# A change to a kernel

A Trainium2 kernel in raw Bass. Each change is traced through the code before it is run; then its result is given, and at the end why.

## The inputs

From the reference program:

~~~python
kernel_name = 'mk_decoder_preln_d2_seqx_r4_66f58d'
~~~

The reference program's inputs, by name, type and shape:

~~~text
x: float32 [8, 512, 256]
ctx_1024: float32 [8, 512, 256]
mask_BxS2_bf1: bool [8, 512]
L0_attn_q_w: float32 [256, 256]
L0_attn_q_b: float32 [256]
L0_attn_k_w: float32 [256, 256]
L0_attn_k_b: float32 [256]
L0_attn_v_w: float32 [256, 256]
L0_attn_v_b: float32 [256]
L0_attn_pk_w: float32 [256, 256]
L0_attn_pk_b: float32 [256]
L0_attn_pv_w: float32 [256, 256]
L0_attn_pv_b: float32 [256]
L0_xattn_W_q: float32 [256, 256]
L0_xattn_W_kv: float32 [256, 512]
L0_xattn_W_c: float32 [256, 256]
L0_ffn_w_gate: float32 [1024, 256]
L0_ffn_w_up: float32 [1024, 256]
L0_ffn_w_down: float32 [256, 1024]
L1_attn_W_qkv: float32 [256, 3072]
L1_attn_W_out: float32 [1024, 256]
L1_xattn_Wq: float32 [256, 256]
L1_xattn_bq: float32 [256]
L1_xattn_Wk: float32 [256, 256]
L1_xattn_bk: float32 [256]
L1_xattn_Wv: float32 [256, 256]
L1_xattn_bv: float32 [256]
L1_xattn_Wo: float32 [256, 256]
L1_xattn_bo: float32 [256]
L1_ffn_router_W: float32 [256, 8]
L1_ffn_router_b: float32 [8]
L1_ffn_W1: float32 [8, 256, 1024]
L1_ffn_b1: float32 [8, 1024]
L1_ffn_W2: float32 [8, 1024, 256]
L1_ffn_b2: float32 [8, 256]
~~~

## The kernel

This version passes the check below. Parts that the changes do not touch are left out, as marked.

~~~python
from contextlib import ExitStack
import numpy as np
import concourse.bass as bass
from concourse import mybir
F32 = mybir.dt.float32
BF16 = mybir.dt.bfloat16
F32R = mybir.dt.float32r
I32 = mybir.dt.int32
U32 = mybir.dt.uint32
U8 = mybir.dt.uint8
ALU = mybir.AluOpType
ACT = mybir.ActivationFunctionType
AX = mybir.AxisListType
P = 128
B, T, C = 8, 512, 256
NT = T // P
KC = C // P
NX = B * NT
H = 16
EPS = 1e-5
MASKED = -1e9
NEG = -1e30
class Loop:
    def __init__(self, sem, per, before=0):
        self.sem, self.per, self.before = sem, per, before
# ... lines 26 to 36 left out
class Space:
    def __init__(self, nc, ctx, name):
        self.nc, self.ctx, self.name, self.sems = nc, ctx, name, []
    def sb(self, name, shape, dt=F32):
        return self.ctx.enter_context(self.nc.sbuf_tensor(f"{self.name}_{name}", shape, dt))
    def ps(self, name, shape, dt=F32):
        return self.ctx.enter_context(self.nc.psum_tensor(f"{self.name}_{name}", shape, dt))
# ... lines 44 to 91 left out
def spread_attention(nc, name, x_mem, consts, wq_d, wk_d, wv_d, wo_d, ctx_d, rope, mask_d):
    D, R, PAIRS, GROUPS = 16, 2, H // 2, H // 4
# ... lines 94 to 97 left out
    NQK = 4
# ... lines 99 to 102 left out
    at = {}
    for b in range(B):
# ... lines 105 to 130 left out
        for m, ts in enumerate(((-14.4, -12.8), (1.6, 3.2))):
            for part, t in enumerate(ts):
                at[("v", b, m, part)] = o + t
        for c, t in enumerate((24.9, 39.2)):
            at[("back", b, c)] = o + t
# ... lines 136 to 150 stand in the diff
    last_part = {"qk": KC - 1, "v": 1, "out": 1}
    def in_order(kinds, when=lambda st: at[st]):
        return sorted((st for st in at if st[0] in kinds), key=when)
    def counted(steps):
        return {st: n + 1 for n, st in enumerate(steps)}
    def finishing(steps):
        return [st for st in steps if st[0] not in last_part or st[3] == last_part[st[0]]]
    RINGED = ("norm", "qk", "rot", "v", "turn", "back", "out", "mt")
    BY_ACT = ("norm", "qk", "v", "back", "value")
    ACT_DMA = [("stack", 0, 0, 3), ("mdma", 0, 0)]
    pe_steps = in_order(RINGED + ("max", "exact", "value"))
# ... lines 162 to 171 left out
    for n, st in enumerate(pe_steps):
        if st[0] in ("max", "exact"):
# ... lines 174 to 182 left out
    for st in pe_steps:
        if st[0] in ("max", "exact"):
            slot[st] = len(seen) % SLOTS
            reused[st] = seen[-SLOTS] if len(seen) >= SLOTS else None
            seen.append(st)
# ... lines 188 to 208 stand in the diff
            pt_slot[st], pt_freed[st] = pt_free.pop(0)
# ... lines 210 to 213 left out
    with ExitStack() as ctx:
        s = Space(nc, ctx, name)
        h_tok = x_mem[:, 0:NT, :]
        hT, cT = s.sb("hT", [P, KC, T]), s.sb("cT", [P, 2, KC, T])
        wq, wk, wv, wo = (s.sb(n, [P, KC, H * D]) for n in ("wq", "wk", "wv", "wo"))
        cos, sin, turnm = s.sb("cos", [P, T]), s.sb("sin", [P, T]), s.sb("turnm", [P, P])
        rows, rsin = s.sb("rows", [P, 2, T]), s.sb("rsin", [P, 2, T])
        parts = s.sb("parts", [P, NQK, 2, T], F32R)
        qs, ks = s.sb("qs", [P, PAIRS, T], F32R), s.sb("ks", [P, PAIRS, T], F32R)
        ones = s.sb("ones", [2, T], F32R)
        nmax = s.sb("nmax", [P, 2, 4, 2 * NT])
# ... lines 225 to 231 left out
        m8, mall, m8r = s.sb("m8", [P, B, T], U8), s.sb("mall", [P, T], BF16), s.sb("m8r", [B, T], U8)
        qmask, kmask = s.sb("qmask", [B, T], F32R), s.sb("kmask", [B, T], F32R)
        S = s.ps("S", [P, SLOTS, R, 512])
        W = s.ps("W", [P, BANKS, 512])
        s_load, s_set, s_pad, s_qmask, s_init = s.sem("load"), s.sem("set"), s.sem("pad"), s.sem("qmask"), s.sem("init")
        s_early, s_ones, s_mask, s_wv, s_stack_act, s_mrow_act = (s.sem(n) for n in ("early", "ones", "mask", "wv_in", "stack_act", "mrow_act"))
        s_wk, s_wq, s_rot, s_m8, s_lows = (s.sem(n) for n in ("wk_in", "wq_in", "rot_in", "m8_in", "lows_in"))
        s_ctx = [s.sem(f"ctx{n}") for n in range(2)]
        s_stack, s_mrow = [s.sem(f"stack{g}") for g in range(GROUPS)], [s.sem(f"mrow{g}") for g in range(GROUPS)]
        s_full, s_act, s_dve = s.sem("full"), s.sem("by_act"), s.sem("by_dve")
        s_guarded, s_maxed, s_scored, s_exped, s_valued = (s.sem(n) for n in ("guarded", "maxed", "scored", "exped", "valued"))
        s_stat, s_root, s_htok, s_high, s_mhi, s_inv = (s.sem(n) for n in ("stat", "root", "htok", "high", "mhi", "inv"))
        s_rope, s_mall = s.sem("rope"), s.sem("mall")
        NDMA, FEWER = 16 * 16, 4 * 16
        ROPE = 4
        def roped(eng, b, n, short=0):
            if (b, n) == (0, 0):
                eng.wait_ge(s_early, ROPE - short)
# ... lines 250 to 270 stand in the diff
                for e in range(2):
                    eng.dma_start(qs[64 * r + QROWS + e:64 * r + QROWS + e + 1, 2 * g:2 * g + 2, :].bitcast(F32),
                                  mrow[32 * e + 8 * r:32 * e + 8 * r + 8, g % 2, :].bitcast(F32)).then_inc(sem, 16)
        def pe_program(pe):
            def free_bank(st):
                before = emptied[st]
                if before:
                    if before[0] in BY_ACT:
                        pe.wait_ge(s_act, nth_act[before])
                    else:
                        pe.wait_ge(s_dve, nth_dve[before])
# ... lines 282 to 290 left out
            for st in pe_steps:
# ... lines 292 to 388 left out
                elif kind == "v":
# ... lines 390 to 396 left out
                                      start=(kc == 0), stop=(kc == KC - 1))
# ... lines 398 to 405 stand in the diff
                if kind == "exact":
# ... lines 407 to 416 left out
                elif kind == "mt":
                    act.wait_ge(s_full, nth_full[st])
                    if nth_mhi[st] > 1:
                        act.wait_ge(s_dve, nth_dve[("mt", b, n - 1) if n else ("mt", b - 1, GROUPS - 1)])
# ... lines 421 to 439 left out
                elif kind == "high":
                    roped(act, b, n, 1)
# ... lines 442 to 444 left out
                    act.copy(parts[:, n, 0, :], rows[:, n % 2, :]).then_inc(s_high, 1)
                elif kind == "v":
                    act.wait_ge(s_full, nth_full[st])
                    if b >= 2:
# ... lines 449 to 456 stand in the diff
                elif kind == "back":
# ... lines 458 to 461 left out
        def dve_program(dve):
            for st in dve_steps:
                kind, b, n = st[:3]
                src = W[:, bank[first_part(st)], :] if first_part(st) in bank else None
                if kind == "max":
# ... lines 467 to 470 left out
                    if b == 0 and n == 0:
                        dve.wait_ge(s_init, 1)
                    dve.wait_ge(s_guarded, nth_max[st])
                    dve.tensor_reduce(nmax[:, g % 2, 0:R, n % PER_G], S[:, slot[st], :, :], AX.X, ALU.max, negate=True).then_inc(s_maxed, 1)
                elif kind == "stat":
# ... lines 476 to 478 left out
                    if n == NT - 1:
# ... lines 480 to 491 stand in the diff
                    dve.wait_ge(s_mhi, nth_mhi[st])
# ... lines 493 to 495 left out
                    dve.scalar_tensor_tensor(out=mrow[:, n % 2, :], in0=mhi[:, :].bitcast(F32), scalar=lows[:, 0:1], in1=src[0:64, 0:P],
                                             op0=ALU.mult, op1=ALU.add).then_inc(s_dve, 1)
                elif kind == "rot":
# ... lines 499 to 504 left out
                    dve.tensor_tensor(rsin[:, n % 2, :], src, sin[:, :], ALU.mult).then_inc(s_dve, 1)
                elif kind == "cosine":
                    dve.wait_ge(s_rot, 48)
                    dve.wait_ge(s_act, nth_act[("qk", b, n, KC - 1)])
                    dve.tensor_tensor(parts[:, n, 1, :].bitcast(F32), rows[:, n % 2, :], cos[:, :], ALU.mult).then_inc(s_early, 1)
                elif kind == "rope":
                    row, low = rows[:, n % 2, :], parts[:, n, 1, :]
# ... lines 512 to 529 left out
                elif kind == "out":
                    dve.wait_ge(s_full, nth_full[st])
                    xt = x_mem[:, NT + b * NT + 2 * n:NT + b * NT + 2 * n + 2, :]
                    dve.tensor_tensor(xt, src.rearrange("p (i c) -> p i c", c=C), xt, ALU.add).then_inc(s_dve, 1)
        def pool_program(pool):
# ... lines 535 to 540 left out
            for st in pool_steps:
                kind, b, n = st[:3]
                if kind == "root":
# ... lines 544 to 548 left out
                    pool.tensor_tensor(rstd[:, :], rstd[:, :], half[:, :], ALU.pow).then_inc(s_root, 1)
                    pool.wait_ge(s_root, 4 * b + 2)
# ... lines 551 to 568 stand in the diff
                            pool.wait_ge(s_early, ROPE)
                        pool.tensor_copy(mall[:, :], m8[:, b, :]).then_inc(s_mall, 1)
                    if n % 2 == 0:
                        pool.wait_ge(s_mall, b + 1)
                        pool.tensor_tensor(row, row, mall[:, :], ALU.mult).then_inc(s_rope, 1)
                    else:
                        pool.sem_inc(s_rope, 1)
                    pool.wait_ge(s_high, nth_high[("high", b, n)])
                    if b:
                        for g in (n // 2 * 2, n // 2 * 2 + 1):
# ... lines 579 to 589 stand in the diff
            sp.wait_ge(s_init, 4)
            for r in range(R):
                sp.dma_start(ks[64 * r + QROWS:64 * r + MROWS, :, :].bitcast(F32),
                             ones[:, :].bitcast(F32).unsqueeze(1).to_broadcast([2, PAIRS, T])).then_inc(s_ones, 16)
                for stack, row in ((qs, qmask), (ks, kmask)):
                    sp.dma_start(stack[64 * r + 3 * D:64 * r + 3 * D + 1, :, :].bitcast(F32),
                                 row[0:1, :].bitcast(F32).unsqueeze(1).to_broadcast([1, PAIRS, T])).then_inc(s_mask, 16)
            for st in sp_steps:
                kind, b, n = st[:3]
                if kind == "ctx":
                    if b == 0:
                        continue
# ... lines 602 to 604 left out
                elif kind == "stack":
# ... lines 606 to 613 stand in the diff
                                     row[b:b + 1, :].bitcast(F32).unsqueeze(1).to_broadcast([1, 2, T])).then_inc(s_stack[g], 16)
                elif kind == "mdma":
                    sp.wait_ge(s_dve, nth_dve[("mt", b, n)])
# ... lines 617 to 634 left out
def window_attention(nc, name, x_mem, consts, wq_d, wk_d, wv_d, wo_d, ctx_d, rope, bias_d):
    D, R, PAIRS, GROUPS = 16, 2, H // 2, H // 4
# ... lines 637 to 641 left out
    NQK = 4
# ... lines 643 to 645 left out
    scale = float(D) ** -0.5
# ... lines 647 to 654 stand in the diff
        for i in range(NT):
            at[("stat", b, i)] = o - 35.4 + i
        at[("root", b, 0)] = o - 31.0
        at[("htok", b, 0)] = o - 29.0
        at[("norm", b, 0)] = o - 25.3
        at[("norm", b, 1)] = o - 23.2
        for n, t in zip(QK_ORDER, (-24.0, -20.0, -16.0, -12.0)):
            for part in range(KC):
                at[("qk", b, n, part)] = o + t + part + 0.5
            at[("rot", b, n)] = o + t + 2.5
# ... lines 665 to 675 left out
        for u in range(UNITS):
            at[("cover_exact", b, u)] = o + u
            at[("cover_max", b, u)] = o + u - LEAD + 0.02
            at[("exact", b, u)] = o + u + 0.04
            at[("max", b, u)] = o + u - LEAD + 0.06
        for m, t in enumerate((-13.0, -9.0)):
            for part in range(2):
                at[("v", b, m, part)] = o + t + 0.4 + 0.3 * part
        for c, t in enumerate((18.7, 26.7)):
            at[("back", b, c)] = o + t
# ... lines 686 to 700 stand in the diff
    last_part = {"qk": KC - 1, "v": 1, "out": 1}
    def in_order(kinds, when=lambda st: at[st]):
        return sorted((st for st in at if st[0] in kinds), key=when)
    def counted(steps):
        return {st: n + 1 for n, st in enumerate(steps)}
    def finishing(steps):
        return [st for st in steps if st[0] not in last_part or st[3] == last_part[st[0]]]
    RINGED = ("norm", "qk", "rot", "v", "turn", "back", "out", "mt", "fix")
    BY_ACT = ("norm", "qk", "v", "back", "value")
    ACT_DMA = [("stack", 0, 0, 3), ("mdma", 0, 0)]
    COVERS = ("cover_max", "cover_exact")
    pe_steps = in_order(RINGED + COVERS + ("max", "exact", "value"))
# ... lines 713 to 722 left out
    for n, st in enumerate(pe_steps):
        if st[0] in COVERS + ("max", "exact"):
# ... lines 725 to 733 left out
    for st in pe_steps:
        if st[0] in COVERS:
# ... lines 736 to 738 left out
            seen.append(st)
# ... lines 740 to 750 stand in the diff
    nth_high = counted([st for st in act_steps if st[0] == "high"])
    nth_mhi = counted([st for st in act_steps if st[0] == "mt"])
    nth_turn = counted([st for st in dve_steps if st[0] == "turn"])
# ... lines 754 to 760 stand in the diff
            pt_slot[st], pt_freed[st] = pt_free.pop(0)
# ... lines 762 to 766 left out
    with ExitStack() as ctx:
        s = Space(nc, ctx, name)
        h_tok = x_mem[:, 0:NT, :]
        hT, cT = s.sb("hT", [P, KC, T]), s.sb("cT", [P, 2, KC, T])
        wq, wk, wv, wo = (s.sb(n, [P, KC, H * D]) for n in ("wq", "wk", "wv", "wo"))
        cos, sin, turnm = s.sb("cos", [P, T]), s.sb("sin", [P, T]), s.sb("turnm", [P, P])
        rows, rsin = s.sb("rows", [P, 2, T]), s.sb("rsin", [P, 2, T])
        parts = s.sb("parts", [P, NQK, 2, T], F32R)
        qs, ks = s.sb("qs", [P, PAIRS, T], F32R), s.sb("ks", [P, PAIRS, T], F32R)
        ones = s.sb("ones", [2, T], F32R)
        nmax = s.sb("nmax", [P, 2, 4, 2 * NT])
        mhi, mrow, lows = s.sb("mhi", [64, P], F32R), s.sb("mrow", [64, 2, P], F32R), s.sb("lows", [64, 1])
        PT = s.sb("PT", [P, PTS, R, T])
        V = s.sb("V", [P, 2, NT, H, 2 * D])
        Oraw, O, OT = s.sb("Oraw", [P, 2, T]), s.sb("O", [P, NT, C]), s.sb("OT", [P, KC, T])
# ... lines 782 to 788 stand in the diff
        S = s.ps("S", [P, SLOTS, R, 512])
        W = s.ps("W", [P, BANKS, 512])
        s_load, s_set, s_pad, s_ones, s_init = s.sem("load"), s.sem("set"), s.sem("pad"), s.sem("ones"), s.sem("init")
        s_early, s_wv, s_stack_act, s_mrow_act = (s.sem(n) for n in ("early", "wv_in", "stack_act", "mrow_act"))
        s_wk, s_wq, s_rot, s_lows, s_bqk, s_bo = (s.sem(n) for n in ("wk_in", "wq_in", "rot_in", "lows_in", "bqk_in", "bo_in"))
        s_band, s_cast, s_bqs, s_wide, s_bias = s.sem("band_in"), s.sem("cast"), s.sem("bqs"), s.sem("wide"), s.sem("bias")
        s_ctx = [s.sem(f"ctx{n}") for n in range(2)]
        s_stack, s_mrow = [s.sem(f"stack{g}") for g in range(GROUPS)], [s.sem(f"mrow{g}") for g in range(GROUPS)]
        s_full, s_act, s_dve = s.sem("full"), s.sem("by_act"), s.sem("by_dve")
        s_guarded, s_maxed, s_scored, s_exped, s_valued = (s.sem(n) for n in ("guarded", "maxed", "scored", "exped", "valued"))
        s_stat, s_root, s_htok, s_high, s_mhi, s_inv = (s.sem(n) for n in ("stat", "root", "htok", "high", "mhi", "inv"))
        s_rope = s.sem("rope")
        NDMA, FEWER = 12 * 16, 0
        ROPE = 3
        def roped(eng, b, n, short=0):
            if (b, n) == (0, 0):
                eng.wait_ge(s_early, ROPE - short)
# ... lines 806 to 826 stand in the diff
                for e in range(2):
                    eng.dma_start(qs[64 * r + QROWS + e:64 * r + QROWS + e + 1, 2 * g:2 * g + 2, :].bitcast(F32),
                                  mrow[32 * e + 8 * r:32 * e + 8 * r + 8, g % 2, :].bitcast(F32)).then_inc(sem, 16)
        def pe_program(pe):
            def free_bank(st):
                before = emptied[st]
                if before:
                    if before[0] in BY_ACT:
                        pe.wait_ge(s_act, nth_act[before])
                    else:
                        pe.wait_ge(s_dve, nth_dve[before])
# ... lines 838 to 846 left out
            for st in pe_steps:
                kind, b, n = st[:3]
                if kind in COVERS:
                    t = unit(n)[1] + (kind == "cover_exact")
                    if st == pe_steps[0]:
                        pe.wait_ge(s_cast, 1)
                    dst = free_slot((kind[6:], b, n))
                    for r in range(R):
                        rows_r = slice(HALF * r, HALF * r + HALF)
                        for h in range(2):
                            pe.matmul(dst[HALF * h:HALF * h + HALF, r, :], ident_bf[rows_r, rows_r],
                                      band[rows_r, h, t:t + 2, :].rearrange("p i c -> p (i c)"), start=True, stop=False, skip_group_check=True)
# ... lines 859 to 971 left out
                elif kind == "v":
# ... lines 973 to 980 left out
                    if part == 1:
# ... lines 982 to 989 stand in the diff
                if kind == "exact":
# ... lines 991 to 993 left out
                    else:
                        act.wait_ge(s_cast, 1)
# ... lines 996 to 1002 left out
                elif kind == "mt":
                    act.wait_ge(s_full, nth_full[st])
                    if nth_mhi[st] > 1:
                        act.wait_ge(s_dve, nth_dve[("mt", b, n - 1) if n else ("mt", b - 1, GROUPS - 1)])
                    act.copy(mhi[:, :], src[0:64, 0:P]).then_inc(s_mhi, 1)
                elif kind == "htok":
                    act.wait_ge(s_root, 4 * (b + 1))
                    if b:
                        act.wait_ge(s_full, nth_full[("norm", b - 1, KC - 1)])
                    for i in range(NT):
                        act.activation(h_tok[:, i, :], x_mem[:, NT + b * NT + i, :], ACT.Identity, bias=shift[:, i:i + 1],
                                       scale=rstd[:, i:i + 1]).then_inc(s_htok, 1)
                elif kind == "norm":
# ... lines 1016 to 1019 left out
                elif kind == "qk":
                    act.wait_ge(s_full, nth_full[st])
                    before = ("rope", b, n - 2) if n >= 2 else ("rope", b - 1, n + 2)
# ... lines 1023 to 1029 stand in the diff
                    act.activation(rows[:, n % 2, :], src, ACT.Identity, bias=bqk[:, KC + c:KC + c + 1] if n % 2 else bqs[:, c:c + 1],
                                   scale=1.0 if n % 2 else scale).then_inc(s_act, 1)
                elif kind == "high":
                    roped(act, b, n, 1)
# ... lines 1034 to 1036 left out
                    act.copy(parts[:, n, 0, :], rows[:, n % 2, :]).then_inc(s_high, 1)
                elif kind == "v":
                    act.wait_ge(s_full, nth_full[st])
                    if b >= 2:
# ... lines 1041 to 1048 stand in the diff
                elif kind == "back":
                    act.wait_ge(s_full, nth_full[st])
# ... lines 1051 to 1053 left out
        def dve_program(dve):
            for st in dve_steps:
                kind, b, n = st[:3]
                src = W[:, bank[first_part(st)], :] if first_part(st) in bank else None
                if kind == "max":
# ... lines 1059 to 1062 left out
                    if b == 0 and n == 0:
                        dve.wait_ge(s_init, 1)
                    dve.wait_ge(s_guarded, nth_max[st])
                    p, t = unit(n)
                    n0 = p % 2 * NT + 2 * t
# ... lines 1068 to 1077 stand in the diff
                        dve.wait_ge(s_root, 4 * b)
                    dve.bn_stats(stats[:, n, :], x_mem[:, NT + b * NT + n, :]).then_inc(s_stat, 1)
                    if n == NT - 1:
# ... lines 1081 to 1091 stand in the diff
                    dve.wait_ge(s_mhi, nth_mhi[st])
# ... lines 1093 to 1095 left out
                    dve.scalar_tensor_tensor(out=mrow[:, n % 2, :], in0=mhi[:, :].bitcast(F32), scalar=lows[:, 0:1], in1=src[0:64, 0:P],
                                             op0=ALU.mult, op1=ALU.add).then_inc(s_dve, 1)
                elif kind == "rot":
# ... lines 1099 to 1104 left out
                    dve.tensor_tensor(rsin[:, n % 2, :], src, sin[:, :], ALU.mult).then_inc(s_dve, 1)
# ... lines 1106 to 1109 left out
                elif kind == "rope":
                    row, low = rows[:, n % 2, :], parts[:, n, 1, :]
# ... lines 1112 to 1134 left out
        def pool_program(pool):
# ... lines 1136 to 1141 left out
            for st in pool_steps:
# ... lines 1143 to 1154 left out
                elif kind == "bias":
                    pool.wait_ge(s_htok, NT * (b + 1))
                    pool.wait_ge(s_dve, nth_dve[("fix", 0, 0)])
                    xt = x_mem[:, NT + b * NT:NT + (b + 1) * NT, :]
                    pool.tensor_tensor(xt, xt, bo[:, :].unsqueeze(1).to_broadcast([P, NT, C]), ALU.add).then_inc(s_bias, 1)
                else:
                    row, base = rows[:, n % 2, :], ROPE * (nth_rope[st] - 1)
# ... lines 1162 to 1171 stand in the diff
                        for g in (n // 2 * 2, n // 2 * 2 + 1):
                            stacked(pool, b - 1, g)
                    pool.tensor_tensor(parts[:, n, 1, :], row, parts[:, n, 0, :].bitcast(F32), ALU.subtract).then_inc(s_rope, 1)
# ... lines 1175 to 1190 stand in the diff
                sp.dma_start(ks[HALF * r + QROWS:HALF * r + MROWS, :, :].bitcast(F32),
                             ones[:, :].bitcast(F32).unsqueeze(1).to_broadcast([2, PAIRS, T])).then_inc(s_ones, 16)
            for st in sp_steps:
                kind, b, n = st[:3]
                if kind == "ctx":
                    if b == 0:
                        continue
# ... lines 1198 to 1200 left out
                elif kind == "stack":
# ... lines 1202 to 1209 stand in the diff
        with nc.Block() as block:
# ... lines 1211 to 1226 left out
def self_attention(nc, x_mem, consts, wq_d, wk_d, wv_d, wo_d):
    D = 64
# ... lines 1229 to 1274 left out
    RINGED = ("q", "k", "v", "norm", "mt", "sum", "out")
# ... lines 1276 to 1281 left out
    for kind in ("exact", "max", "av", "sum"):
        counted[kind] = lambda k, kind=kind: k == kind
    class Pass:
        def __init__(self, which, prev=None):
# ... lines 1286 to 1297 left out
    with ExitStack() as ctx:
        s = Space(nc, ctx, "self1")
        h_tok = x_mem[:, 0:NT, :]
        wq, wk, wv = (s.sb(n, [P, KC, H * D], F32R) for n in ("wq", "wk", "wv"))
# ... lines 1302 to 1305 left out
        nmax = s.sb("nmax", [P, NT, P])
        mrow = s.sb("mrow", [P, T], F32R)
        ones_r, ones = s.sb("ones_r", [P, P], F32R), s.sb("ones", [P, D])
# ... lines 1309 to 1319 left out
        s_load, s_set, s_cast, s_low = s.sem("load"), s.sem("set"), s.sem("cast"), s.sem("low")
# ... lines 1321 to 1595 left out
    def __init__(self, s, tensor, banks, steps, drained_by, before=None):
        self.tensor, self.banks, self.steps = tensor, banks, steps
        self.before = before or self
# ... lines 1599 to 1602 left out
        for st, e in zip(steps, self.who):
# ... lines 1604 to 1619 left out
    def wait_full(self, eng, it, st, iterations=0):
        self.full.wait(eng, it, self.place[st] + 1 + iterations * self.full.per)
    def wait_drained(self, eng, it, st, iterations=0):
# ... lines 1623 to 1625 left out
BAND = LOOKBACK + P
# ... lines 1627 to 1653 left out
        bias, shift, phrase = s.sb("bias", [P, 2, BAND]), s.sb("shift", [P, BAND]), s.sb("phrase", [P, BAND])
# ... lines 1655 to 1659 left out
        pair, epair, nmax = s.sb("pair", [P, NT, 2]), s.sb("epair", [P, NT, 2]), s.sb("nmax", [P, NT])
# ... lines 1661 to 1666 left out
        S = s.ps("S", [P, NT, 512])
# ... lines 1668 to 1675 left out
        s_stat = Loop(s.sem("stat"), 2 * NT)
# ... lines 1677 to 1894 left out
INNER = 1024
# ... lines 1896 to 1915 left out
        wq = {n: s.sb("wq_" + n, [P, 2 * INNER], BF16) for n in names}
        part, mean, winv = s.sb("part", [P, 3]), s.sb("mean", [P, 3]), s.sb("winv", [P, 3])
        ones = s.sb("ones", [P, P])
# ... lines 1919 to 1942 left out
        s_stat = Loop(s.sem("stat"), 2 * NT)
# ... lines 1944 to 2201 left out
        later32, later, ones = s.sb("later32", [P, P]), s.sb("later", [P, P], BF16), s.sb("ones", [P, P], BF16)
# ... lines 2203 to 2205 left out
        row = s.sb("row", [P, NX])
# ... lines 2207 to 2375 left out
    s_turned, s_moved, s_first, s_act, s_dve, s_second, s_y = (s.sem(n) for n in ("turned", "moved", "first", "by_act", "by_dve", "second", "y"))
# ... lines 2377 to 2504 left out
def build(nc, a, outs, phases=("band", "cross0", "ffn", "self", "cross1", "moe")):
    with ExitStack() as ctx:
# ... lines 2507 to 2530 left out
        if "band" in phases:
# ... lines 2532 to 2538 left out
            self_attention(nc, x_mem, consts, a["L1_attn_W_q"], a["L1_attn_W_k"], a["L1_attn_W_v"], a["L1_attn_W_out"])
# ... lines 2540 to 2546 stand in the diff
            with nc.Block() as block:
# ... lines 2548 to 2551 left out
def rotation_tables():
    D = C // H
    f = np.float32
    d = np.arange(P) % 32 // 2
# ... lines 2556 to 2570 left out
def spread_order():
    D = C // H
# ... lines 2573 to 2604 left out
def laid_out(inputs):
# ... lines 2606 to 2618 left out
    qkv = a["L1_attn_W_qkv"].reshape(C, -1, 3)
    for n, name in enumerate("qkv"):
        m[f"L1_attn_W_{name}"] = qkv[:, :, n]
    m["L1_attn_W_out"] = a["L1_attn_W_out"]
    for n in "qkvo":
# ... lines 2624 to 2629 stand in the diff
    return {k: np.ascontiguousarray(v) for k, v in m.items()}
# ... lines 2631 to 2642 left out
~~~

## The check

Each version is built for the chip and then run in the instruction-level simulator with its race detector on. The run must end, and the outputs must be finite and agree with the reference within bounds. A version can fail by a data race, a semaphore race, a deadlock, NaN or inf, wrong values, a read of memory that it has not written, or a refusal by the build. The simulator fills memory that was never written with NaN and refuses most reads of bytes that still belong to an earlier tile.

## Change 1, to the kernel above

~~~diff
--- before.py
+++ after.py
@@ -136,15 +136,21 @@
         for m, ts in enumerate(((41.6, 42.0), (43.2, 43.25))):
             for part, t in enumerate(ts):
                 at[("out", b, m, part)] = o + t
-    start = {("htok", 0, 0): -29.2, ("norm", 0, 0): -28.0, ("norm", 0, 1): -27.9,
-             ("rot", 0, 1): -29.0, ("rope", 0, 1): -28.9, ("high", 0, 1): -27.6,
-             ("cosine", 0, 0): -27.3, ("rot", 0, 0): -27.0, ("rope", 0, 0): -26.65, ("high", 0, 0): -26.9,
-             ("rot", 0, 3): -26.4, ("rope", 0, 3): -26.0, ("high", 0, 3): -25.8,
-             ("rot", 0, 2): -25.5, ("rope", 0, 2): -25.4, ("high", 0, 2): -25.0}
-    for n, t in ((1, -30.0), (0, -27.5), (3, -27.2), (2, -26.3)):
+    start = {("root", 0, 0): -31.5, ("htok", 0, 0): -31.1, ("root", 1, 0): -31.0, ("htok", 1, 0): -28.3,
+             ("init", 0, 0): -31.4, ("cosine", 0, 0): -29.65,
+             ("rot", 0, 1): -29.5, ("rope", 0, 1): -29.6, ("high", 0, 1): -29.15,
+             ("rot", 0, 0): -29.4, ("rope", 0, 0): -29.0, ("high", 0, 0): -29.0,
+             ("rot", 0, 3): -28.2, ("rope", 0, 3): -28.0, ("high", 0, 3): -27.8,
+             ("rot", 0, 2): -27.7, ("rope", 0, 2): -27.5, ("high", 0, 2): -26.5, ("mall", 0, 0): -30.95, ("cast", 0, 0): -30.9}
+    for c in range(KC):
+        start[("norm", 0, c)] = -30.9 + 0.1 * c
+    for i in range(NT):
+        start[("stat", 0, i)] = -40.0 + i
+        start[("stat", 1, i)] = -31.2 + 0.05 * i
+    for n, t in ((1, -30.0), (0, -29.8), (3, -28.8), (2, -28.0)):
         for part in range(KC):
             start[("qk", 0, n, part)] = t + 0.1 * part
-    for m, t in enumerate((-29.5, -28.5)):
+    for m, t in enumerate((-29.2, -28.5)):
         for part in range(2):
             start[("v", 0, m, part)] = t + 0.1 * part
     at.update(start)
@@ -188,21 +194,21 @@
     def soon(st, lag):
         return min(at[st] + lag, next_use.get(st, 1e9) - 0.01)
     act_steps = in_order(("exact", "htok", "high", "mt") + BY_ACT)
-    act_steps = sorted(act_steps + ACT_DMA, key=lambda st: -26.5 if st[0] == "stack" else at[st])
+    act_steps = sorted(act_steps + ACT_DMA, key=lambda st: -28.95 if st[0] == "stack" else at[st])
     act_steps = [st for st in act_steps if st in finishing(act_steps) and (st[0] != "value" or st[3] == NT - 1)]
     dve_kinds = ("rot", "turn", "out", "mt")
     dve_steps = finishing(in_order(("max", "stat") + dve_kinds, lambda st: soon(st, 0.3) if st[0] in dve_kinds else at[st]))
-    dve_steps = sorted(dve_steps + [("cosine", 0, 0), ("rope", 0, 0)],
+    dve_steps = sorted(dve_steps + [("cosine", 0, 0), ("rope", 0, 0), ("init", 0, 0), ("cast", 0, 0)],
                        key=lambda st: soon(st, 0.3) if st[0] in dve_kinds else at[st])
     nth_act = counted([st for st in act_steps if st[0] in BY_ACT])
     nth_dve = counted([st for st in dve_steps if st[0] in dve_kinds])
     nth_high = counted([st for st in act_steps if st[0] == "high"])
     nth_mhi = counted([st for st in act_steps if st[0] == "mt"])
     nth_turn = counted([st for st in dve_steps if st[0] == "turn"])
-    pool_steps = in_order(("root", "rope"))
+    pool_steps = in_order(("root", "rope", "mall"))
     pool_steps.remove(("rope", 0, 0))
     nth_rope = counted([st for st in pool_steps if st[0] == "rope"])
-    sp_steps = [st for st in in_order(("ctx", "stack", "mdma")) if st not in ACT_DMA]
+    sp_steps = [st for st in in_order(("ctx", "stack", "mdma")) if st not in ACT_DMA + [("stack", 0, 0, 1)]]
     pt_slot, pt_freed, pt_free = {}, {}, [(n, None) for n in range(PTS)]
     for st in pe_steps:
         if st[0] == "exact":
@@ -250,21 +256,22 @@
             else:
                 eng.wait_ge(s_rope, ROPE * nth_rope[("rope", b, n)] - short)
         def stacked(eng, b, g):
-            eng.wait_ge(s_stack[g], NDMA * (b + 1) - FEWER - (3 * 16 if g == 0 else 0))
+            eng.wait_ge(s_stack[g], NDMA * (b + 1) - FEWER - (4 * 16 if g == 0 else 0))
             if b == 0 and g == 0:
-                eng.wait_ge(s_stack_act, 3 * 16)
+                eng.wait_ge(s_stack_act, 4 * 16)
         def rows_in(eng, b, g):
             if (b, g) == (0, 0):
                 eng.wait_ge(s_mrow_act, 64)
             else:
                 eng.wait_ge(s_mrow[g], 64 * (b + (g > 0)))
-        def stack_dmas(eng, st, sem):
-            g, (which, r) = st[2], ((1, 0), (1, 1), (0, 0), (0, 1))[st[3]]
+        def stack_dmas(eng, g, which, r, parts_of, sem):
             qk = g // 2 * 2 + which
             stack = (qs, ks)[which]
             pair = slice(2 * g, 2 * g + 2)
             from_ = slice(64 * (g % 2) + 32 * r, 64 * (g % 2) + 32 * r + 32)
             for j, e in enumerate((0, 0, 1) if which else (0, 1, 0)):
+                if e not in parts_of:
+                    continue
                 eng.dma_start(stack[64 * r + j * D:64 * r + (j + 1) * D, pair, :].bitcast(F32), parts[from_, qk, e, :].bitcast(F32)).then_inc(sem, 16)
         def maxima_dmas(eng, g, sem):
             for r in range(R):
@@ -398,8 +405,8 @@
                     if part == 1:
                         m.then_inc(s_full, 1)
         def act_program(act):
+            act.dma_start(wq[:, :, :], wq_d.rearrange("(k p) n -> p k n", p=P)).then_inc(s_wq, 16)
             act.dma_start(wv[:, :, :], wv_d.rearrange("(k p) n -> p k n", p=P)).then_inc(s_wv, 16)
-            act.dma_start(wq[:, :, :], wq_d.rearrange("(k p) n -> p k n", p=P)).then_inc(s_wq, 16)
             for st in act_steps:
                 kind, b, n = st[:3]
                 src = W[:, bank[first_part(st)], :] if first_part(st) in bank else None
@@ -449,8 +456,9 @@
                         act.wait_ge(s_valued, nth_value[("value", b - 2, GROUPS - 1, 2 * n + 1)])
                     act.copy(V[:, b % 2, 2 * n:2 * n + 2, :, 0:D], src.rearrange("p (i h d) -> p i h d", i=2, d=D)).then_inc(s_act, 1)
                 elif kind == "stack":
-                    roped(act, b, 0)
-                    stack_dmas(act, st, s_stack_act)
+                    act.wait_ge(s_high, nth_high[("high", b, 0)])
+                    for r in range(R):
+                        stack_dmas(act, 0, 0, r, (0,), s_stack_act)
                 elif kind == "mdma":
                     act.wait_ge(s_dve, nth_dve[("mt", b, n)])
                     maxima_dmas(act, n, s_mrow_act)
@@ -480,12 +488,13 @@
                         dve.wait_ge(s_stat, 2 * NT * b + NT)
                         for i in range(NT):
                             dve.bn_aggr(mv[:, i, :], stats[:, i, :]).then_inc(s_stat, 1)
-                        if b == 0:
-                            dve.memset(nmax[:, :, :, :], 0.0).then_inc(s_init, 1)
-                            dve.memset(ones[:, :].bitcast(F32), 1.0).then_inc(s_init, 1)
-                            dve.wait_ge(s_qmask, 16)
-                            dve.tensor_copy(qmask[:, :], m8r[:, :]).then_inc(s_init, 1)
-                            dve.tensor_scalar(kmask[:, :], m8r[:, :], -MASKED, MASKED, ALU.mult, ALU.add).then_inc(s_init, 1)
+                elif kind == "init":
+                    dve.memset(nmax[:, :, :, :], 0.0).then_inc(s_init, 1)
+                    dve.memset(ones[:, :].bitcast(F32), 1.0).then_inc(s_init, 1)
+                elif kind == "cast":
+                    dve.wait_ge(s_qmask, 16)
+                    dve.tensor_copy(qmask[:, :], m8r[:, :]).then_inc(s_init, 1)
+                    dve.tensor_scalar(kmask[:, :], m8r[:, :], -MASKED, MASKED, ALU.mult, ALU.add).then_inc(s_init, 1)
                 elif kind == "mt":
                     if b == 0 and n == 0:
                         dve.wait_ge(s_lows, 16)
@@ -551,18 +560,24 @@
                     pool.tensor_tensor(shift[:, :], mv[:, :, 0], rstd[:, :], ALU.mult).then_inc(s_root, 1)
                     pool.wait_ge(s_root, 4 * b + 3)
                     pool.tensor_tensor(shift[:, :], shift[:, :], minus[:, :], ALU.mult).then_inc(s_root, 1)
-                    if b == 0:
-                        pool.wait_ge(s_m8, 16)
-                        pool.tensor_copy(mall[:, :], m8[:, b, :]).then_inc(s_mall, 1)
+                elif kind == "mall":
+                    pool.wait_ge(s_m8, 16)
+                    pool.tensor_copy(mall[:, :], m8[:, b, :]).then_inc(s_mall, 1)
                 else:
                     row, base = rows[:, n % 2, :], ROPE * (nth_rope[st] - 1)
                     if b == 0:
                         pool.wait_ge(s_rot, 48)
                     pool.wait_ge(s_act, nth_act[("qk", b, n, KC - 1)])
-                    pool.wait_ge(s_dve, nth_dve[("rot", b, n)])
-                    pool.tensor_tensor(row, row, cos[:, :], ALU.mult).then_inc(s_rope, 1)
+                    if (b, n) == (0, 1):
+                        turned = parts[:, n, 1, :].bitcast(F32)
+                    else:
+                        turned = row
+                        pool.wait_ge(s_dve, nth_dve[("rot", b, n)])
+                    pool.tensor_tensor(turned, row, cos[:, :], ALU.mult).then_inc(s_rope, 1)
                     pool.wait_ge(s_rope, base + 1)
-                    pool.tensor_tensor(row, row, rsin[:, n % 2, :], ALU.add).then_inc(s_rope, 1)
+                    if (b, n) == (0, 1):
+                        pool.wait_ge(s_dve, nth_dve[("rot", b, n)])
+                    pool.tensor_tensor(row, turned, rsin[:, n % 2, :], ALU.add).then_inc(s_rope, 1)
                     pool.wait_ge(s_rope, base + 2)
                     if n == 0:
                         if b == 1:
@@ -579,11 +594,11 @@
                             stacked(pool, b - 1, g)
                     pool.tensor_tensor(parts[:, n, 1, :], row, parts[:, n, 0, :].bitcast(F32), ALU.subtract).then_inc(s_rope, 1)
         def sp_program(sp):
+            sp.dma_start(m8r[:, :], mask_d).then_inc(s_qmask, 16)
             sp.dma_start(wk[:, :, :], wk_d.rearrange("(k p) n -> p k n", p=P)).then_inc(s_wk, 16)
             sp.dma_start(cT[:, 0, :, :], ctx_d[0].rearrange("(k p) t -> p k t", p=P)).then_inc(s_ctx[0], 16)
             for t, d in zip((turnm, sin, cos), rope[::-1]):
                 sp.dma_start(t[:, :], d).then_inc(s_rot, 16)
-            sp.dma_start(m8r[:, :], mask_d).then_inc(s_qmask, 16)
             sp.dma_start(m8[:, :, :], mask_d.unsqueeze(0).partition_broadcast(P)).then_inc(s_m8, 16)
             sp.dma_start(lows[:, :], consts["lows_d"]).then_inc(s_lows, 16)
             sp.dma_start(wo[:, :, :], wo_d.rearrange("(k p) n -> p k n", p=P)).then_inc(s_load, 16)
@@ -606,8 +621,18 @@
                     g, (which, r) = n, ((1, 0), (1, 1), (0, 0), (0, 1))[st[3]]
                     if b and st[3] == 0:
                         sp.wait_ge(s_scored, nth_exact[("exact", b - 1, PER_G * g + PER_G - 1)])
+                    if (b, g) == (0, 0):
+                        for e in range(2):
+                            if which and e == 0:
+                                sp.wait_ge(s_high, nth_high[("high", b, which)])
+                            elif e:
+                                roped(sp, b, which)
+                            for r in range(R):
+                                if which or e:
+                                    stack_dmas(sp, g, which, r, (e,), s_stack[g])
+                        continue
                     roped(sp, b, g // 2 * 2 + which)
-                    stack_dmas(sp, st, s_stack[g])
+                    stack_dmas(sp, g, which, r, (0, 1), s_stack[g])
                     if b:
                         stack, row = ((qs, qmask), (ks, kmask))[which]
                         sp.dma_start(stack[64 * r + 3 * D:64 * r + 3 * D + 1, 2 * g:2 * g + 2, :].bitcast(F32),
@@ -647,8 +672,8 @@
     def unit(u):
         return u // PER_G * 2 + u % 2, u // 2 % 2
     at = {}
-    at[("wide", 0, 0)] = -15.0
-    at[("fix", 0, 0)] = -14.0
+    at[("wide", 0, 0)] = -7.5
+    at[("fix", 0, 0)] = -2.5
     for b in range(B):
         o = UNITS * b
         at[("ctx", b, 0)] = o - 36.0
@@ -686,15 +711,21 @@
         for m, t in enumerate((27.4, 31.4)):
             for part in range(2):
                 at[("out", b, m, part)] = o + t + 0.3 * part
-    start = {("htok", 0, 0): -29.2, ("norm", 0, 0): -28.0, ("norm", 0, 1): -27.9,
-             ("rot", 0, 1): -29.0, ("rope", 0, 1): -28.9, ("high", 0, 1): -27.6,
-             ("cosine", 0, 0): -27.3, ("rot", 0, 0): -27.0, ("rope", 0, 0): -26.65, ("high", 0, 0): -26.9,
-             ("rot", 0, 3): -26.4, ("rope", 0, 3): -26.0, ("high", 0, 3): -25.8,
-             ("rot", 0, 2): -25.5, ("rope", 0, 2): -25.4, ("high", 0, 2): -25.0}
-    for n, t in ((1, -30.0), (0, -27.5), (3, -27.2), (2, -26.3)):
+    start = {("root", 0, 0): -31.5, ("htok", 0, 0): -31.1, ("root", 1, 0): -31.0, ("htok", 1, 0): -28.3,
+             ("init", 0, 0): -31.4, ("cosine", 0, 0): -29.65,
+             ("rot", 0, 1): -29.5, ("rope", 0, 1): -29.6, ("high", 0, 1): -29.15,
+             ("rot", 0, 0): -29.4, ("rope", 0, 0): -29.0, ("high", 0, 0): -29.0,
+             ("rot", 0, 3): -28.2, ("rope", 0, 3): -28.0, ("high", 0, 3): -27.8,
+             ("rot", 0, 2): -27.7, ("rope", 0, 2): -27.5, ("high", 0, 2): -26.5, ("cast", 0, 0): -28.9, ("bias", 0, 0): 2.0}
+    for c in range(KC):
+        start[("norm", 0, c)] = -30.9 + 0.1 * c
+    for i in range(NT):
+        start[("stat", 0, i)] = -40.0 + i
+        start[("stat", 1, i)] = -31.2 + 0.05 * i
+    for n, t in ((1, -30.0), (0, -29.8), (3, -28.8), (2, -28.0)):
         for part in range(KC):
             start[("qk", 0, n, part)] = t + 0.1 * part
-    for m, t in enumerate((-29.5, -28.5)):
+    for m, t in enumerate((-29.2, -28.5)):
         for part in range(2):
             start[("v", 0, m, part)] = t + 0.1 * part
     at.update(start)
@@ -740,11 +771,11 @@
     def soon(st, lag):
         return min(at[st] + lag, next_use.get(st, 1e9) - 0.01)
     act_steps = in_order(("exact", "htok", "high", "mt") + BY_ACT)
-    act_steps = sorted(act_steps + ACT_DMA, key=lambda st: -26.5 if st[0] == "stack" else at[st])
+    act_steps = sorted(act_steps + ACT_DMA, key=lambda st: -28.95 if st[0] == "stack" else at[st])
     act_steps = [st for st in act_steps if st in finishing(act_steps) and (st[0] != "value" or st[3] == NT - 1)]
     dve_kinds = ("rot", "turn", "out", "mt", "fix")
     dve_steps = finishing(in_order(("max", "stat", "wide") + dve_kinds, lambda st: soon(st, 0.3) if st[0] in dve_kinds else at[st]))
-    dve_steps = sorted(dve_steps + [("cosine", 0, 0), ("rope", 0, 0)],
+    dve_steps = sorted(dve_steps + [("cosine", 0, 0), ("rope", 0, 0), ("init", 0, 0), ("cast", 0, 0)],
                        key=lambda st: soon(st, 0.3) if st[0] in dve_kinds else at[st])
     nth_act = counted([st for st in act_steps if st[0] in BY_ACT])
     nth_dve = counted([st for st in dve_steps if st[0] in dve_kinds])
@@ -754,7 +785,7 @@
     pool_steps = in_order(("root", "rope", "bias"))
     pool_steps.remove(("rope", 0, 0))
     nth_rope = counted([st for st in pool_steps if st[0] == "rope"])
-    sp_steps = [st for st in in_order(("ctx", "stack", "mdma")) if st not in ACT_DMA]
+    sp_steps = [st for st in in_order(("ctx", "stack", "mdma")) if st not in ACT_DMA + [("stack", 0, 0, 1)]]
     pt_slot, pt_freed, pt_free = {}, {}, [(n, None) for n in range(PTS)]
     for st in pe_steps:
         if st[0] == "exact":
@@ -782,7 +813,7 @@
         rinv = s.sb("rinv", [P, NT, 4])
         stats, mv, rstd, half, eps = s.sb("stats", [P, NT, 6]), s.sb("mv", [P, NT, 2]), s.sb("rstd", [P, NT]), s.sb("half", [P, NT]), s.sb("eps", [P, NT])
         minus, shift = s.sb("minus", [P, NT]), s.sb("shift", [P, NT])
-        bqk, bqs, bv = s.sb("bqk", [P, 2 * KC]), s.sb("bqs", [P, KC]), s.sb("bv", [P, KC])
+        bqk, bqs = s.sb("bqk", [P, 3 * KC]), s.sb("bqs", [P, KC])
         bvs, bo = s.sb("bvs", [P, KC, P]), s.sb("bo", [P, C])
         band = s.sb("band", [P, 2, 4, 2 * P], BF16)
         band32 = PT[:, 0:2, :, :].rearrange("p h r (i c) -> p h (r i) c", i=2)
@@ -806,21 +837,22 @@
             else:
                 eng.wait_ge(s_rope, ROPE * nth_rope[("rope", b, n)] - short)
         def stacked(eng, b, g):
-            eng.wait_ge(s_stack[g], NDMA * (b + 1) - FEWER - (3 * 16 if g == 0 else 0))
+            eng.wait_ge(s_stack[g], NDMA * (b + 1) - FEWER - (4 * 16 if g == 0 else 0))
             if b == 0 and g == 0:
-                eng.wait_ge(s_stack_act, 3 * 16)
+                eng.wait_ge(s_stack_act, 4 * 16)
         def rows_in(eng, b, g):
             if (b, g) == (0, 0):
                 eng.wait_ge(s_mrow_act, 64)
             else:
                 eng.wait_ge(s_mrow[g], 64 * (b + (g > 0)))
-        def stack_dmas(eng, st, sem):
-            g, (which, r) = st[2], ((1, 0), (1, 1), (0, 0), (0, 1))[st[3]]
+        def stack_dmas(eng, g, which, r, parts_of, sem):
             qk = g // 2 * 2 + which
             stack = (qs, ks)[which]
             pair = slice(2 * g, 2 * g + 2)
             from_ = slice(64 * (g % 2) + 32 * r, 64 * (g % 2) + 32 * r + 32)
             for j, e in enumerate((0, 0, 1) if which else (0, 1, 0)):
+                if e not in parts_of:
+                    continue
                 eng.dma_start(stack[64 * r + j * D:64 * r + (j + 1) * D, pair, :].bitcast(F32), parts[from_, qk, e, :].bitcast(F32)).then_inc(sem, 16)
         def maxima_dmas(eng, g, sem):
             for r in range(R):
@@ -982,8 +1014,8 @@
                         m.then_inc(s_full, 1)
         act_qk = [st for st in act_steps if st[0] == "qk"]
         def act_program(act):
+            act.dma_start(wq[:, :, :], wq_d.rearrange("(k p) n -> p k n", p=P)).then_inc(s_wq, 16)
             act.dma_start(wv[:, :, :], wv_d.rearrange("(k p) n -> p k n", p=P)).then_inc(s_wv, 16)
-            act.dma_start(wq[:, :, :], wq_d.rearrange("(k p) n -> p k n", p=P)).then_inc(s_wq, 16)
             for st in act_steps:
                 kind, b, n = st[:3]
                 src = W[:, bank[first_part(st)], :] if first_part(st) in bank else None
@@ -1023,7 +1055,7 @@
                     if before in at:
                         roped(act, *before[1:])
                     if b == 0 and st == act_qk[0]:
-                        act.wait_ge(s_bqk, 64)
+                        act.wait_ge(s_bqk, 16)
                         act.activation(bqs[:, :], bqk[:, 0:KC], ACT.Identity, scale=scale).then_inc(s_bqs, 1)
                         act.wait_ge(s_bqs, 1)
                     c = n // 2
@@ -1041,8 +1073,9 @@
                         act.wait_ge(s_valued, nth_value[("value", b - 2, GROUPS - 1, 2 * n + 1)])
                     act.copy(V[:, b % 2, 2 * n:2 * n + 2, :, 0:D], src.rearrange("p (i h d) -> p i h d", i=2, d=D)).then_inc(s_act, 1)
                 elif kind == "stack":
-                    roped(act, b, 0)
-                    stack_dmas(act, st, s_stack_act)
+                    act.wait_ge(s_high, nth_high[("high", b, 0)])
+                    for r in range(R):
+                        stack_dmas(act, 0, 0, r, (0,), s_stack_act)
                 elif kind == "mdma":
                     act.wait_ge(s_dve, nth_dve[("mt", b, n)])
                     maxima_dmas(act, n, s_mrow_act)
@@ -1068,10 +1101,11 @@
                     dve.tensor_reduce(nmax[:, g % 2, 0:R, n0:n0 + 2], S[:, slot[st], :, :].rearrange("p r (i c) -> p r i c", i=2),
                                       AX.X, ALU.max, negate=True).then_inc(s_maxed, 1)
                 elif kind == "wide":
-                    dve.wait_ge(s_bo, 48)
-                    dve.tensor_copy(bvs[:, :, :], bv[:, :].unsqueeze(2).to_broadcast([P, KC, P])).then_inc(s_wide, 1)
+                    dve.wait_ge(s_bqk, 16)
+                    dve.tensor_copy(bvs[:, :, :], bqk[:, 2 * KC:3 * KC].unsqueeze(2).to_broadcast([P, KC, P])).then_inc(s_wide, 1)
                 elif kind == "fix":
                     dve.wait_ge(s_full, nth_full[st])
+                    dve.wait_ge(s_bo, 16)
                     dve.tensor_tensor(bo[:, :], src[:, 0:C], bo[:, :], ALU.add).then_inc(s_dve, 1)
                 elif kind == "stat":
                     if b and n == 0:
@@ -1081,11 +1115,12 @@
                         dve.wait_ge(s_stat, 2 * NT * b + NT)
                         for i in range(NT):
                             dve.bn_aggr(mv[:, i, :], stats[:, i, :]).then_inc(s_stat, 1)
-                        if b == 0:
-                            dve.memset(nmax[:, :, :, :], 0.0).then_inc(s_init, 1)
-                            dve.memset(ones[:, :].bitcast(F32), 1.0).then_inc(s_init, 1)
-                            dve.wait_ge(s_band, 16)
-                            dve.tensor_copy(band[:, :, :, :], band32).then_inc(s_cast, 1)
+                elif kind == "init":
+                    dve.memset(nmax[:, :, :, :], 0.0).then_inc(s_init, 1)
+                    dve.memset(ones[:, :].bitcast(F32), 1.0).then_inc(s_init, 1)
+                elif kind == "cast":
+                    dve.wait_ge(s_band, 16)
+                    dve.tensor_copy(band[:, :, :, :], band32).then_inc(s_cast, 1)
                 elif kind == "mt":
                     if b == 0 and n == 0:
                         dve.wait_ge(s_lows, 16)
@@ -1162,10 +1197,16 @@
                     if b == 0:
                         pool.wait_ge(s_rot, 48)
                     pool.wait_ge(s_act, nth_act[("qk", b, n, KC - 1)])
-                    pool.wait_ge(s_dve, nth_dve[("rot", b, n)])
-                    pool.tensor_tensor(row, row, cos[:, :], ALU.mult).then_inc(s_rope, 1)
+                    if (b, n) == (0, 1):
+                        turned = parts[:, n, 1, :].bitcast(F32)
+                    else:
+                        turned = row
+                        pool.wait_ge(s_dve, nth_dve[("rot", b, n)])
+                    pool.tensor_tensor(turned, row, cos[:, :], ALU.mult).then_inc(s_rope, 1)
                     pool.wait_ge(s_rope, base + 1)
-                    pool.tensor_tensor(row, row, rsin[:, n % 2, :], ALU.add).then_inc(s_rope, 1)
+                    if (b, n) == (0, 1):
+                        pool.wait_ge(s_dve, nth_dve[("rot", b, n)])
+                    pool.tensor_tensor(row, turned, rsin[:, n % 2, :], ALU.add).then_inc(s_rope, 1)
                     pool.wait_ge(s_rope, base + 2)
                     pool.wait_ge(s_high, nth_high[("high", b, n)])
                     if b:
@@ -1175,16 +1216,12 @@
         def sp_program(sp):
             sp.dma_start(wk[:, :, :], wk_d.rearrange("(k p) n -> p k n", p=P)).then_inc(s_wk, 16)
             sp.dma_start(cT[:, 0, :, :], ctx_d[0].rearrange("(k p) t -> p k t", p=P)).then_inc(s_ctx[0], 16)
-            for n, d in enumerate(bias_d[:2]):
-                for c in range(KC):
-                    sp.dma_start(bqk[:, n * KC + c:n * KC + c + 1], d[c * P:(c + 1) * P].unsqueeze(1)).then_inc(s_bqk, 16)
+            sp.dma_start(bqk[:, :], bias_d[0]).then_inc(s_bqk, 16)
             for t, d in zip((turnm, sin, cos), rope[::-1]):
                 sp.dma_start(t[:, :], d).then_inc(s_rot, 16)
             sp.dma_start(band32, consts["window_band"]).then_inc(s_band, 16)
             sp.dma_start(lows[:, :], consts["lows_d"]).then_inc(s_lows, 16)
-            for c in range(KC):
-                sp.dma_start(bv[:, c:c + 1], bias_d[2][c * P:(c + 1) * P].unsqueeze(1)).then_inc(s_bo, 16)
-            sp.dma_start(bo[:, :], bias_d[3].unsqueeze(0).partition_broadcast(P)).then_inc(s_bo, 16)
+            sp.dma_start(bo[:, :], bias_d[1].unsqueeze(0).partition_broadcast(P)).then_inc(s_bo, 16)
             sp.dma_start(wo[:, :, :], wo_d.rearrange("(k p) n -> p k n", p=P)).then_inc(s_load, 16)
             sp.wait_ge(s_init, 2)
             for r in range(R):
@@ -1202,8 +1239,18 @@
                     g, (which, r) = n, ((1, 0), (1, 1), (0, 0), (0, 1))[st[3]]
                     if b and st[3] == 0:
                         sp.wait_ge(s_scored, nth_exact[("exact", b - 1, PER_G * g + PER_G - 1)])
+                    if (b, g) == (0, 0):
+                        for e in range(2):
+                            if which and e == 0:
+                                sp.wait_ge(s_high, nth_high[("high", b, which)])
+                            elif e:
+                                roped(sp, b, which)
+                            for r in range(R):
+                                if which or e:
+                                    stack_dmas(sp, g, which, r, (e,), s_stack[g])
+                        continue
                     roped(sp, b, g // 2 * 2 + which)
-                    stack_dmas(sp, st, s_stack[g])
+                    stack_dmas(sp, g, which, r, (0, 1), s_stack[g])
                 elif kind == "mdma":
                     sp.wait_ge(s_dve, nth_dve[("mt", b, n)])
                     maxima_dmas(sp, n, s_mrow[n])
@@ -2540,7 +2587,7 @@
         if "cross1" in phases:
             window_attention(nc, "cross1", x_mem, consts, a["L1_xattn_WqT"], a["L1_xattn_WkT"], a["L1_xattn_WvT"], a["L1_xattn_WoT"],
                              a["ctx_T"], (a["cos1"], a["sin1"], a["turn1"]),
-                             (a["L1_xattn_bq"], a["L1_xattn_bk"], a["L1_xattn_bv"], a["L1_xattn_bo"]))
+                             (a["L1_xattn_bqkv"], a["L1_xattn_bo"]))
         if "moe" in phases:
             mixture(nc, x_all, consts, a, outs)
         else:
@@ -2624,6 +2671,7 @@
         order = spread if n in "qk" else slice(None)
         m[f"L1_xattn_W{n}T"] = a[f"L1_xattn_W{n}"].T[:, order]
         m[f"L1_xattn_b{n}"] = a[f"L1_xattn_b{n}"][order]
+    m["L1_xattn_bqkv"] = np.concatenate([m.pop(f"L1_xattn_b{n}").reshape(KC, P) for n in "qkv"]).T
     for n in ("router_W", "router_b", "W1", "b1", "W2", "b2"):
         m[f"L1_ffn_{n}"] = a[f"L1_ffn_{n}"]
     m["L1_ffn_W1"] = m["L1_ffn_W1"].reshape(-1, KC, P, D_FF).transpose(0, 2, 1, 3)
~~~

### Trace

1. The diff, in order.
   - Both attention functions: `start` retimes root, stat, htok, norm, qk, rot, rope, high and v. It adds separate `init` and `cast` DVE steps, plus `mall` (cross0 Pool) and `bias` at 2.0 (cross1).
   - The ACT stack key becomes -28.95, and `("stack", 0, 0, 1)` leaves SP.
   - `stacked` subtracts 4*16, and `stack_dmas` filters by `parts_of`.
   - The wq load precedes wv.
   - Pool's first product for (0, 1) goes to `parts[:, 1, 1, :]`.
   - SP splits group 0, batch 0 into high and low parts. m8r loads first.
   - cross1 only: `bv` merges into `bqk` [P, 6], the counts on s_bqk and s_bo change, wide/fix move, and the host builds `L1_xattn_bqkv`.

2. Early stat/root for batch 1. DVE order is stat(0,0..3) at -40..-37, init at -31.4, then stat(1,*) at -31.2..-31.05. Can stat(1) overwrite `stats`/`mv` before root(0) has read them? cross1 prints `dve.wait_ge(s_root, 4 * b)`, that is 4 for b = 1; cross0's equivalent is left out. Pool runs root(0) at -31.5, which needs only stat(0), so the wait can be met. root(1) overwrites rstd and shift, which htok(0) reads on ACT; its opening waits are left out. htok(0) at -31.1 heads ACT and depends on `s_root` 4 only, so a wait for it cannot close a cycle. htok(1) at -28.3 waits for `s_root` 8 and the full norm(0,1), now at -30.8 on PE. All are issued earlier.

3. Opening rope chain, as a deadlock question.
   - ACT order: htok0, norm0, norm1, qk1 (-29.9), qk0 (-29.7), high1 (-29.15), v0 (-29.1), high0 (-29.0), stack (-28.95), qk3, v1, htok1, qk2, high3, high2.
   - DVE order: cosine (-29.65), rot1 (-29.2), rot0 (-29.1), rope0 (-29.0), rot3 (-27.9), rot2 (-27.4).
   - high1 needs all but one of Pool rope(0,1)'s increments. Pool needs DVE rot1, which needs PE rot1 (-29.5), which needs ACT qk1: earlier on every queue.
   - high0 needs s_early at ROPE-1. The DVE rope0 body is partly unseen, but its last operation needs only high0, and in cross0 the mask comes from Pool's mall at -30.95, ahead of rope(0,1).
   - qk3 then waits on the whole of rope(0,1), which needs high1, already earlier. No cycle appears.

4. Pool's moved write. Does `rows[:, 1, :]` get overwritten while PE reads it for rot? For (0,1) the product goes to `parts[:, 1, 1, :].bitcast(F32)`. The in-place `row` write comes after `pool.wait_ge(s_dve, nth_dve[("rot", b, n)])`, and that DVE result follows PE's read. The addition reads `turned` after `s_rope` base+1, so the eight cores are ordered by a semaphore. The later subtraction overwrites `parts[:,1,1]` after base+2. The low-part stack DMA waits on full `roped`, so it never takes the temporary. The increment count is unchanged.

5. Stack counts.
   - ACT: which = 0, tuple (0,1,0), e = 0 gives 2 DMAs per r over two r, 4 DMAs, 64 on s_stack_act; the wait is 4*16.
   - SP: step 0 has which = 1, tuple (0,0,1). e = 0 gives 4 and e = 1 gives 2. Step 2 has which = 0, and e = 1 gives 2. Total 8, or 128.
   - cross0 `stacked`: 256-64-64 = 128. cross1: 192-0-64 = 128. At b = 1 cross0 adds 256, 384 = 512-128.
   - SP's high part waits on s_high 1 (high1 is first in order). ACT's waits on s_high 2 (high0), already issued on its own queue.
   - Removed step 1 and ACT's step 3 are both replaced by the loops over r. Every row block is written once.

6. cross0 init/cast. SP waits s_init 4: two memsets and two casts on DVE. cast at -30.9 waits for s_qmask, whose DMA is now SP's first instruction, before the blocking wait. First max waits s_init 1, and the nmax memset is still first. The mall copy is still one s_mall increment for b = 0. Closed.

7. Biases. Three [KC, P] arrays concatenated give [6, 128], transposed [128, 6], made contiguous at return. `bqk[:, 0:2]` is q, `KC + c` is k, 4:6 is v. A single DMA gives 16, matching both s_bqk waits. `bvs` reads the v columns after that wait. `fix` waits s_bo 16 after s_full. `bias_d[1]` is bo; the tuple has two entries and indexes 0 and 1 only. `bias` at 2.0 waits for fix at -2.5, issued earlier on DVE. Whether bias(1) still follows bias(0) on Pool depends on a left-out time.

8. Window band cast. Formerly the cast ran inside stat(0,3), before every rot. Now it sits at -28.9, after rot1, rot0 and rope0. ACT's first PT write has `act.wait_ge(s_cast, 1)`, which protects band32, an alias of PT. On PE the printed wait is under `if st == pe_steps[0]` inside the COVERS branch. pe_steps[0] is now norm(0,0) at -30.9, and before it was qk(0,1) at -30.0 unless LEAD exceeds 30, which would put max ahead of its own operands' production. So this wait looks inert in both versions, and the ordering must come through other semaphores.

9. Does PE inherit an order after the cast? The ring sequence is norm, norm, qk1, qk0, rot1, rot0, v0, qk3, v1, rot3, qk2, rot2. Assuming round-robin, two W banks would have rot2 reuse rot3's bank: `pe.wait_ge(s_dve, nth_dve[before])` then covers DVE rot3, issued after cast, ahead of the first cover. With four banks rot2 would reuse qk3's bank, and no printed PE wait before the cover would follow cast. SLOTS, BANKS and the cover's remaining waits are left out, so this stays open and is the chief risk.

10. Weighing. The counts, the opening chain, the temporary and the merged bias close on printed lines. The riskiest new access is PE's read of `band` after the later cast; the ring's wait on rot3 closes it if W has two banks. Forecast: a pass is more likely, with a data race on `band` as the main alternative.

Verdict before the run: it passes the check (chance of passing: 66 in 100).

### Result

The version failed with a data race.

~~~text
RaceCondition: Single-core race (core 0)
READ(cross1_band) without proper synchronization with prior op WRITE(cross1_band) which is DVE instruction #2338, but this READ is only synchronized with DVE instructions through #2337.
Prior Instruction I-17127 : DVE TensorCopy wait:S[cross1_band_in]>=16 out=[dt.bfloat16@cross1_band_set:[[2048, 128], [1, 2048]]] in=[dt.float32@cross1_PT_set:[[8192, 128], [1, 2048]]]  update:S[cross1_cast]++1
Current Instruction I-12159 :  PE Matmult out=[dt.float32@cross1_S_set:[[2048, 64], [1, 512]]] in=[dt.bfloat16@cross1_band_set:[[2048, 64], [1, 512]], dt.bfloat16@all_ident_bf_set:[[128, 64], [1, 64]]] start_tensor_calc=True stop_tensor_calc=False tile_size=(64, 64) tile_position=(0, 0) 
~~~

## Trying a fix

Steps 8 and 9 found it: `st == pe_steps[0]` is false for every cover. PE's read of `cross1_band` follows DVE only through #2337; the moved cast is #2338. PE must wait for `s_cast` at its first cover; the ring happens not to supply that.

~~~diff
--- before.py
+++ after.py
@@ -881,5 +881,5 @@
                 if kind in COVERS:
                     t = unit(n)[1] + (kind == "cover_exact")
-                    if st == pe_steps[0]:
+                    if st == next(step for step in pe_steps if step[0] in COVERS):
                         pe.wait_ge(s_cast, 1)
                     dst = free_slot((kind[6:], b, n))
~~~

The first cover now waits for the cast's own increment, and later covers follow it in PE's queue. No count changes. A cycle is unlikely: PE was already ordered behind #2337, directly in front of the cast, which otherwise needs only the `s_band` load that SP issues before its first wait. The remaining risk is a second fault hidden by this race, most likely around the moved `bias` and `fix`, whose left-out lines cannot be checked. Chance of passing: 80 in 100.

The patched version passed the check.

The run confirms that PE lacked a wait for the cast: with the guard matching a cover, no race is reported, and the feared second fault around `bias` and `fix` did not appear. The patched version was not run on a chip. This cures the fault: the existing wait now executes once, on the first cover. It gives up only PE's freedom to start covers before the cast ends; every retiming stays.

## Why change 1 failed

The rule: a read on one engine needs a semaphore path from the write on another. The Trainium skill's page "Trainium Architecture — The Big Picture" says engines run in parallel and synchronize only through semaphores.

Before the change the cast stood inside stat(0,3), at -32.4, so waits reaching any rot or rope(0,0) covered it.

On a chip PE could read band before the cast lands and bias scores with wrong bytes.

The trace in hindsight. Steps 8 and 10 went wrong. Step 8 correctly found the guard "inert in both versions", then asserted that "the ordering must come through other semaphores". That holds for the passing kernel, and was carried over before step 9 asked whether the cast's new place kept it. Step 9 rightly left the point open, finding cover only under "Assuming round-robin, two W banks". Step 10 named the race on `band`, yet still forecast a pass. It also says that the opening chain closes "on printed lines", though step 3 calls the rope0 body "partly unseen".

The printed keys were enough to distrust it. The cast at -28.9 falls behind rot1, rot0 and rope(0,0), so waits reaching those no longer reach the cast, and no printed line supplies an unconditional replacement.

The message shows that PE had not inherited rot3, which follows the cast, so the wait on rot3 that step 9 drew from two banks did not come ahead of that cover. The counts in step 5 (64, 128 and 384) and the ring sequence in step 9 recount correctly.

To carry over. When a producer is moved later on its engine's queue, check whether each consumer's own wait actually executes, since a guard keyed to `steps[0]` may name another kind of step. If it does not, recheck whether inherited waits still reach the producer's new place.
